# Deeper load ring and a two-step lag between scores and finish in the output pass of a graph attention kernel

A Trainium2 kernel in raw Bass, reviewed for correctness before it was run.

## The reference

~~~python
import numpy as np
import jax
import jax.numpy as jnp
def _softmax(x, axis=-1):
    return jax.nn.softmax(x, axis=axis)
def _gelu(x):
    return jax.nn.gelu(x, approximate=True)
def _silu(x):
    return jax.nn.silu(x)
def _sigmoid(x):
    return jax.nn.sigmoid(x)
def _layernorm(x, axis=-1, eps=1e-05):
    m = jnp.mean(x, axis=axis, keepdims=True)
    v = jnp.var(x, axis=axis, keepdims=True)
    return (x - m) / jnp.sqrt(v + eps)
def _scatter_add(tgt, idx, src, axis=0):
    return tgt.at[idx].add(src)
def _segment_sum(src, seg, n):
    return jax.ops.segment_sum(src, seg, n)
kernel_name = 'mk_gnn_preln_d1_gnn_r8_719f78'
def setup_inputs(seed: int=0):
    np.random.seed(seed)
    _w = jnp.asarray
    def _rec_inputs():
        import jax
        import jax.numpy as jnp
        _gk = jax.random.key(seed)
        x = -0.000202 + 1 * jax.random.normal(jax.random.fold_in(_gk, 1), (12500, 128), jnp.float32)
        _s = jax.random.randint(jax.random.fold_in(_gk, 2), (100000,), 0, 12500, jnp.int32)
        _d = jax.random.randint(jax.random.fold_in(_gk, 3), (100000,), 0, 12500, jnp.int32)
        _loop = jnp.arange(12500, dtype=jnp.int32)
        src = jnp.concatenate([_s, _d, _loop])
        dst = jnp.concatenate([_d, _s, _loop])
        _o = jnp.argsort(dst, stable=True)
        src = src[_o]
        dst = dst[_o]
        edge_attr_128 = -8.513e-05 + 0.999844 * jax.random.normal(jax.random.fold_in(_gk, 12), (212500, 128), jnp.float32)
        edge_weight1 = jax.random.uniform(jax.random.fold_in(_gk, 13), (212500, 1), jnp.float32, 0.0, 0.999998)
        return (x, src, dst, edge_attr_128, edge_weight1)
    x, src, dst, edge_attr_128, edge_weight1 = _rec_inputs()
    def _L0_gnn_setup():
        import jax, jax.numpy as jnp
        import numpy as np
        import math
        NUM_HEADS = 8
        HEAD_DIM = 16
        SCALE = 1.0 / math.sqrt(HEAD_DIM)
        def _segment_softmax(logits, seg, num):
            m = jax.ops.segment_max(logits, seg, num_segments=num)
            m = jax.lax.stop_gradient(jnp.where(jnp.isfinite(m), m, 0.0))
            e = jnp.exp(logits - m[seg])
            den = jax.ops.segment_sum(e, seg, num_segments=num)
            den = jnp.where(den == 0, 1.0, den)
            return e / den[seg]
        key = jax.random.key(seed)
        ks = jax.random.split(key, 9)
        N, E, F = (6250, 80000, 128)
        node_h = jax.random.normal(ks[0], (N, F), jnp.float32)
        edge_h = jax.random.normal(ks[1], (E, F), jnp.float32)
        distance = jax.random.uniform(ks[2], (E, 1), jnp.float32, minval=0.1, maxval=1.0)
        src = jax.random.randint(ks[3], (E,), 0, N, jnp.int32)
        dst = jax.random.randint(ks[4], (E,), 0, N, jnp.int32)
        def lin(k):
            kw, kb = jax.random.split(k)
            W = jax.random.normal(kw, (F, F), jnp.float32) / math.sqrt(F)
            b = jax.random.normal(kb, (F,), jnp.float32) * 0.02
            return (W, b)
        Wq, bq = lin(ks[5])
        Wk, bk = lin(ks[6])
        Wv, bv = lin(ks[7])
        Wo, bo = lin(ks[8])
        lam = jnp.array(1.0, jnp.float32)
        return dict(node_h=node_h, edge_h=edge_h, distance=distance, Wq=Wq, bq=bq, Wk=Wk, bk=bk, Wv=Wv, bv=bv, Wo=Wo, bo=bo, lam=lam, src=src, dst=dst)
    _L0_gnn_all = _L0_gnn_setup()
    _L0_gnn_in = {k: v for k, v in _L0_gnn_all.items() if k in ('Wq', 'bq', 'Wk', 'bk', 'Wv', 'bv', 'Wo', 'bo', 'lam')}
    del _L0_gnn_all
    return {'x': x, 'src': src, 'dst': dst, 'edge_attr_128': edge_attr_128, 'edge_weight1': edge_weight1, 'L0_gnn_Wq': _L0_gnn_in['Wq'], 'L0_gnn_bq': _L0_gnn_in['bq'], 'L0_gnn_Wk': _L0_gnn_in['Wk'], 'L0_gnn_bk': _L0_gnn_in['bk'], 'L0_gnn_Wv': _L0_gnn_in['Wv'], 'L0_gnn_bv': _L0_gnn_in['bv'], 'L0_gnn_Wo': _L0_gnn_in['Wo'], 'L0_gnn_bo': _L0_gnn_in['bo'], 'L0_gnn_lam': _L0_gnn_in['lam']}
def reference(x, src, dst, edge_attr_128, edge_weight1, L0_gnn_Wq, L0_gnn_bq, L0_gnn_Wk, L0_gnn_bk, L0_gnn_Wv, L0_gnn_bv, L0_gnn_Wo, L0_gnn_bo, L0_gnn_lam):
    import jax
    import jax.numpy as jnp
    def _L0_gnn_ref(node_h, edge_h, distance, Wq, bq, Wk, bk, Wv, bv, Wo, bo, lam, src, dst):
        import jax, jax.numpy as jnp
        import numpy as np
        import math
        NUM_HEADS = 8
        HEAD_DIM = 16
        SCALE = 1.0 / math.sqrt(HEAD_DIM)
        def _segment_softmax(logits, seg, num):
            m = jax.ops.segment_max(logits, seg, num_segments=num)
            m = jax.lax.stop_gradient(jnp.where(jnp.isfinite(m), m, 0.0))
            e = jnp.exp(logits - m[seg])
            den = jax.ops.segment_sum(e, seg, num_segments=num)
            den = jnp.where(den == 0, 1.0, den)
            return e / den[seg]
        N = node_h.shape[0]
        q = (node_h @ Wq.T + bq).reshape(N, NUM_HEADS, HEAD_DIM)
        k = (edge_h @ Wk.T + bk).reshape(-1, NUM_HEADS, HEAD_DIM)
        v = (node_h @ Wv.T + bv).reshape(N, NUM_HEADS, HEAD_DIM)
        qs, qd = (q[src], q[dst])
        in_m = jnp.sum(qs * k, axis=-1)
        out_m = jnp.sum(qd * k, axis=-1)
        diag_m = jnp.sum(qs * qd, axis=-1)
        att = jnp.power(distance, lam)
        score = (_segment_softmax(in_m * SCALE, dst, N) + _segment_softmax(out_m * SCALE, dst, N) + _segment_softmax(diag_m * SCALE, dst, N)) * att
        h = jax.ops.segment_sum(score[..., None] * v[dst], dst, num_segments=N)
        h = h.reshape(N, NUM_HEADS * HEAD_DIM)
        out = h @ Wo.T + bo
        return jax.nn.leaky_relu(out, negative_slope=0.1)
    h = jnp.maximum(_layernorm(x, axis=-1), 0.0)
    x = x + _L0_gnn_ref(h, edge_attr_128, edge_weight1, L0_gnn_Wq, L0_gnn_bq, L0_gnn_Wk, L0_gnn_bk, L0_gnn_Wv, L0_gnn_bv, L0_gnn_Wo, L0_gnn_bo, L0_gnn_lam, src, dst)
    return x
_drawn_inputs = setup_inputs
def setup_inputs(seed=0):
    import zlib
    import numpy as np
    out = dict(_drawn_inputs(seed))
    spreads = {}
    factors = {'L0_gnn_bq': 40.855, 'L0_gnn_bk': 64.0, 'L0_gnn_bv': 3.508, 'L0_gnn_bo': 5.336}
    for name, (base, spread) in spreads.items():
        noise = np.random.default_rng([zlib.crc32(name.encode()), seed]).standard_normal(out[name].shape)
        drawn = base * np.exp(spread * noise) if base else spread * noise
        out[name] = jnp.asarray(drawn.astype(out[name].dtype))
    for name, factor in factors.items():
        out[name] = (out[name] * factor).astype(out[name].dtype)
    return out
~~~

## The kernel before

This version passed the check below.

Parts that the change does not touch are left out, as marked.

~~~python
import itertools
from contextlib import ExitStack
import concourse.bass as bass
from concourse import mybir
ALU = mybir.AluOpType
ACT = mybir.ActivationFunctionType
AX_X = mybir.AxisListType.X
F32 = mybir.dt.float32
I32 = mybir.dt.int32
BF16 = mybir.dt.bfloat16
P = 128
N, E, F = 12500, 212500, 128
H, D = 8, 16
SCALE = 1.0 / D ** 0.5
EPS = 1e-5
SLOPE = 0.1
NT = -(-N // P)
NPAD = P * NT
HALF = NT // 14
NSTEP = NT // HALF
NCH = -(-E // (P * P))
T = NCH * P
EPAD = P * T
SUP = 16
NSUP = P // SUP
GRP = 4
NG = SUP // GRP
QUAD = 4
RING = 2 * NG
RST = 4
A = 3
CH = A * H
W1 = P + 1
ROW = 3 * CH
BIG = 2.0 ** 100
NN = NT + 1
NCOL = NCH * NSUP
NQUAD = NCOL // QUAD
NGRP = NCOL * NG
LB = 11
NB = NN // LB
TINY = 2.0 ** -63
# ... lines 43 to 46 left out
def gnn_kernel(nc, x, idx, dst_rows, dst_prev, dst_first, tile_first, ea, dist, wqvT, bqv, wkT, bk, woT, bo, lam,
               ident_in, iota_in, ramp_in, node_in, heads_in, out):
    q_tab = nc.dram_tensor("q_tab", (NPAD + P, F), F32, kind="Internal").ap()
    near_tab = nc.dram_tensor("near_tab", (NSUP, NCH, SUP, P), BF16, kind="Internal").ap()
    v_tab = nc.dram_tensor("v_tab", (NPAD, F), F32, kind="Internal").ap()
    pa_tab = nc.dram_tensor("pa_tab", (P, NCH, (A + 1) * W1), F32, kind="Internal").ap()
    state = nc.dram_tensor("state", (EPAD, ROW), F32, kind="Internal").ap()
    x_v = x.rearrange("(p t) f -> p (t f)", p=P)
    q_v = q_tab[0:NPAD, :].rearrange("(p t) f -> p (t f)", p=P)
    v_v = v_tab.rearrange("(p t) f -> p (t f)", p=P)
    out_v = out.rearrange("(p t) f -> p (t f)", p=P)
    state_u = state.rearrange("(u p r) k -> u p r k", p=P, r=SUP)
    with ExitStack() as ctx:
        def sb(name, shape, dt=F32):
            return ctx.enter_context(nc.sbuf_tensor(name, shape, dt))
        def sem(name):
            return ctx.enter_context(nc.semaphore(name))
# ... lines 64 to 95 left out
def node_pass(nc, env):
# ... lines 97 to 100 left out
    rows_i, rows_in, rows_used, idx, idx_sb, idx_in, count = (env[k] for k in (
        "rows_i", "rows_in", "rows_used", "idx", "idx_sb", "idx_in", "count"))
    x_v, q_v, v_v, q_tab, dst_rows, dst_prev, dst_first, near_tab = (env[k] for k in (
        "x_v", "q_v", "v_v", "q_tab", "dst_rows", "dst_prev", "dst_first", "near_tab"))
    NLOAD = 9
    PARTS = (range(0, HALF // 2 + 1), range(HALF // 2 + 1, HALF))
    with ExitStack() as ctx:
        def sb(name, shape, dt=F32):
            return ctx.enter_context(nc.sbuf_tensor(name, shape, dt))
        def psum(name, shape):
            return ctx.enter_context(nc.psum_tensor(name, shape, F32))
        def sem(name):
            return ctx.enter_context(nc.semaphore(name))
        xs = sb("xs", [P, NT, F])
        stats = sb("stats", [P, 2, HALF, 6])
        mv = sb("mv", [P, 2, HALF, 2])
# ... lines 117 to 121 left out
        qs = sb("qs", [P, 2, HALF, F])
        vs = sb("vs", [P, 2, HALF, F])
        hT_ps = psum("hT_ps", [P, 2, 8, P])
        qv_ps = psum("qv_ps", [P, 8, 2 * F])
# ... lines 126 to 194 left out
        def _(sp):
            def load(k, b):
                need(sp, stat_step, k - 1)
                sp.dma_start(xs[:, bass.ds(k * HALF, HALF), :].rearrange("p t f -> p (t f)"),
                             x_v[:, bass.ds(k * HALF * F, HALF * F)]).then_inc(x_in[b], 16)
            def store(k, b):
                sp.wait_ge(qv_copied, 2 * k + 2)
                sp.dma_start(q_v[:, bass.ds(k * HALF * F, HALF * F)], qs[:, b, :, :]).then_inc(q_out[b], 16)
                sp.dma_start(v_v[:, bass.ds(k * HALF * F, HALF * F)], vs[:, b, :, :]).then_inc(q_out[b], 16)
            sp.dma_start(first_i[:, :], dst_first.rearrange("o (p c) -> (o p) c", c=NCH)).then_inc(first_in, 16)
            sp.dma_start(ramp[:, :], env["ramp_in"].to_broadcast([P, P])).then_inc(first_in, 16)
            load(0, 0)
            sp.dma_start(dst_i[:, 0, :], dst_rows.rearrange("(p c) i -> p (c i)", p=P)).then_inc(dst_in, 16)
            load(1, 1)
            load(2, 0)
            load(3, 1)
            sp.dma_start(dst_i[:, 1, :], dst_prev).then_inc(prev_in, 16)
            sp.dma_start(dist_sb[:, :], env["dist"]).then_inc(dist_in, 16)
            load(4, 0)
            for q in range(QUAD):
                sp.dma_start(idx_sb[:, q, :], idx[q]).then_inc(idx_in[q], 16)
            sp.dma_start(bases[:, :], env["tile_first"]).then_inc(bases_in, 16)
            with sp.Fori(0, NSTEP // 2 - 3) as w:
                for b in range(2):
                    load(2 * w + 5 + b, 1 - b)
                    store(2 * w + b, b)
            load(NSTEP - 1, 1)
            for k in range(NSTEP - 6, NSTEP):
                store(k, k % 2)
            sp.wait_ge(zeros_ready, 1)
# ... lines 225 to 237 left out
            for b in range(2):
                sp.wait_ge(q_out[b], 32 * (NSTEP // 2))
            sp.wait_ge(consts, 16 * NLOAD)
            sp.wait_ge(bases_in, 16)
        @block.scalar
        def _(act):
# ... lines 244 to 252 left out
            def spread(k, b):
                act.wait_ge(mv_ready, k + 1)
                nc.scalar.activation(sd[:, bass.ds(k * HALF, HALF)], mv[:, b, :, 1], ACT.Sqrt,
                                     bias=eps_sb[:, 0:1]).then_inc(sd_ready, 1)
            def norm_relu(k, b):
                act.wait_ge(nmr_ready, k + 1)
                for j in range(HALF):
                    n = bass.ds(k * HALF + j, 1)
                    h = nc.scalar.activation(hb[:, b, j, :], xs[:, n, :].rearrange("p o f -> p (o f)"), ACT.Relu,
                                             bias=nmr[:, n], scale=rstd[:, n])
                h.then_inc(h_ready, 1)
# ... lines 264 to 275 left out
            norm_relu(2, 0)
            with act.Fori(1, NSTEP // 2 - 1) as w:
                copy_turned(2 * w - 1, 1)
                spread(2 * w + 2, 0)
# ... lines 280 to 282 left out
                norm_relu(2 * w + 2, 0)
            copy_turned(NSTEP - 3, 1)
            norm_relu(NSTEP - 1, 1)
            copy_turned(NSTEP - 2, 0)
            copy_turned(NSTEP - 1, 1)
            act.wait_ge(clipped_ready, 1)
            nc.scalar.activation(clipped[:, :], clipped[:, :], ACT.Ln).then_inc(ln_ready, 1)
# ... lines 290 to 292 left out
        def _(pe):
# ... lines 294 to 316 left out
            project(0, 0)
            with pe.Fori(1, NSTEP // 2) as w:
                turn(2 * w, 0)
                project(2 * w - 1, 1)
                turn(2 * w + 1, 1)
                project(2 * w, 0)
            project(NSTEP - 1, 1)
        @block.gpsimd
        def _(pool):
            def batch(m):
# ... lines 327 to 329 left out
                for j in range(LB):
                    pool.indirect_dma_start(out=rows_i[:, m % 2, j * P:(j + 1) * P], out_offset=None, in_=dst_rows,
                                            in_offset=bass.IndirectOffsetOnAxis(
                                                ap=tile_i[:, m * LB + j:m * LB + j + 1], axis=0)
                                            ).then_inc(rows_in[m % 2], 16)
# ... lines 335 to 339 left out
        def _(dve):
# ... lines 341 to 367 left out
            def normalise(k, b):
                dve.wait_ge(sd_ready, k + 1)
                n = bass.ds(k * HALF, HALF)
                nc.vector.reciprocal(rstd[:, n], sd[:, n]).then_inc(rstd_ready, 1)
                dve.wait_ge(rstd_ready, k + 1)
                nc.vector.scalar_tensor_tensor(out=nmr[:, n], in0=mv[:, b, :, 0], scalar=-1.0, in1=rstd[:, n],
                                               op0=ALU.mult, op1=ALU.mult).then_inc(nmr_ready, 1)
            def node_stats(k, w, b):
                dve.wait_ge(x_in[b], 16 * (w + 1))
                for j in range(HALF):
                    s = nc.vector.bn_stats(stats[:, b, j, :],
                                           xs[:, bass.ds(k * HALF + j, 1), :].rearrange("p o f -> p (o f)"))
                s.then_inc(stat_step, 1)
                dve.wait_ge(stat_step, k + 1)
# ... lines 382 to 386 left out
            def take_qv(k, w, b):
                need(dve, q_out[b], 32 * w)
                for part, tiles in enumerate(PARTS):
                    dve.wait_ge(qv_ready, 2 * k + 1 + part)
                    j0, j1 = tiles[0], tiles[-1] + 1
                    for o, c0 in ((qs, 0), (vs, F)):
                        c = nc.vector.tensor_tensor(o[:, b, j0:j1, :], qv_ps[:, j0:j1, c0:c0 + F],
                                                    bqv_sb[:, None, c0:c0 + F].to_broadcast([P, j1 - j0, F]),
# ... lines 395 to 453 left out
            pair(0, 2)
            for w in range(1, NSTEP // 2):
                pair(w, min(2, 2 * (NSTEP // 2 - 1 - w) - 1))
                if w == 2:
                    marks()
# ... lines 459 to 463 left out
def edge_pass(nc, env):
# ... lines 465 to 471 left out
    with ExitStack() as ctx:
        def sb(name, shape, dt=F32):
            return ctx.enter_context(nc.sbuf_tensor(name, shape, dt))
        def psum(name, shape):
            return ctx.enter_context(nc.psum_tensor(name, shape, F32))
        def sem(name):
            return ctx.enter_context(nc.semaphore(name))
# ... lines 479 to 563 left out
        def over_units(eng, unit):
            for q in range(QUAD):
                unit(0, q)
            with eng.Fori(1, NQUAD - 1) as h:
                for q in range(QUAD):
                    unit(h, q)
# ... lines 570 to 578 left out
        def _(sp):
            def unit(h, q):
                u = QUAD * h + q
                if not isinstance(h, int) or h > 0:
                    sp.wait_ge(qs_turned, NG * (u - QUAD + 1))
                    sp.dma_start(idx_sb[:, q, :], idx[bass.ds(u, 1), :, :].rearrange("a p n -> (a p) n")
                                 ).then_inc(idx_in[q], 16)
                need(sp, onehot_ready, NG * (u - QUAD + 1))
                sp.dma_start(near_sb[:, q, :, :].rearrange("p m i -> p (m i)"),
                             near_tab[bass.ds(u % NSUP, 1), bass.ds(u // NSUP, 1), :, :].rearrange(
                                 "a c m i -> (a c) (m i)").to_broadcast([P, SUP * P])).then_inc(near_in[q], 16)
                need(sp, k_ready, NG * (u - QUAD + 1))
                sp.dma_start(ea_sb[:, q, :], ea[bass.ds(u, 1), :, :].rearrange("a p n -> (a p) n")
                             ).then_inc(ea_in[q], 16)
                for g in range(NG):
                    r, _ = slot(q, g)
                    _, base = nc.values_load_multi_w_load_instructions(
                        bases[0:1, bass.ds(u * SUP + g * GRP, GRP)], engines=(mybir.EngineType.SP,),
                        min_val=0, max_val=N, skip_runtime_bounds_check_because="dst is a node's number")
                    need(sp, qd_ready, NG * u + g - RING + 1)
                    for j in range(GRP):
                        sp.dma_start(window[:, r, j, :], q_tab[bass.ds(base[j], P), :]).then_inc(window_in[r], 16)
                need(sp, weighted_ready, u - QUAD + 1)
                sp.dma_start(pa_sb[:, q, :, :].rearrange("p k i -> p (k i)"),
                             pa_tab[bass.ds(u % NSUP * SUP, SUP), bass.ds(u // NSUP, 1), :].to_broadcast(
                                 [SUP, H, (A + 1) * W1])).then_inc(pa_in[q], 16)
            over_units(sp, unit)
# ... lines 606 to 611 left out
        def _(pool):
            def unit(h, q):
                u = QUAD * h + q
                pool.wait_ge(idx_in[q], 16 * (h + 1))
                for g in range(NG):
# ... lines 617 to 619 left out
                    for j in range(GRP):
                        pool.indirect_dma_start(
                            out=qsrc[:, r, j, :], out_offset=None, in_=q_tab,
                            in_offset=bass.IndirectOffsetOnAxis(
                                ap=idx_sb[:, q, g * GRP + j:g * GRP + j + 1], axis=0)
                        ).then_inc(q_in[r], 16)
# ... lines 626 to 628 left out
            pool.indirect_dma_start(out=fix[:, :, :].rearrange("p k c -> p (k c)"), out_offset=None, in_=state,
                                    in_offset=bass.IndirectOffsetOnAxis(ap=fix_i[:, 0:1], axis=0)
                                    ).then_inc(fix_in, 16)
            pool.wait_ge(fixed_ready, 1)
            pool.indirect_dma_start(out=state, out_offset=bass.IndirectOffsetOnAxis(ap=fix_i[:, 0:1], axis=0),
                                    in_=fixed[:, :, :].rearrange("p k c -> p (k c)"), in_offset=None
                                    ).then_inc(fix_out, 16)
# ... lines 636 to 717 left out
        def _(act):
# ... lines 719 to 728 left out
            def take_logits(v):
# ... lines 730 to 733 left out
                need(act, held_ready, v - 1)
                nc.scalar.copy(terms[:, 0:3, :, 0], held[:, bass.ds(v % NSUP, 1), :, :].rearrange("p s k a -> p (s k) a")
                               ).then_inc(terms_ready, 1)
            def exps(v, b):
# ... lines 738 to 749 left out
            def hold(v, b):
                nc.scalar.copy(held[:, bass.ds(v % NSUP, 1), :, :].rearrange("p s k a -> p (s k) a"),
                               sums[:, b, :, :, P]).then_inc(held_ready, 1)
            def store(v, b):
                act.wait_ge(rows_ready, 3 * (v + 1))
                act.dma_start(state_u[bass.ds(v, 1), :, :, :].rearrange("u p r k -> (u p) (r k)"),
                              rows[:, b, :, :].rearrange("p r k -> p (r k)")).then_inc(rows_out[b], 16)
            def finish_unit(v, b):
# ... lines 758 to 860 left out
            def join_ends():
                dve.wait_ge(ends_turned, 1)
                nc.vector.tensor_copy(ends[:, 0:3, :], k_ps[0:CH, 0, 0:3 * P].rearrange("p (k n) -> p k n", k=3))
                nc.vector.tensor_copy(ends[:, 3:5, :], qd_ps[0:CH, 0:2 * P].rearrange("p (k n) -> p k n", k=2)
                                      ).then_inc(join_step, 1)
                dve.wait_ge(join_step, 1)
                nc.vector.tensor_tensor_scan(open_[:, 0, 1:W1], ends[:, 3, :], ends[:, 0, :], -BIG, ALU.add, ALU.max
                                             ).then_inc(join_step, 1)
                dve.wait_ge(join_step, 2)
                nc.vector.tensor_tensor(diff[:, 0, :], open_[:, 0, 0:P], ends[:, 3, :], ALU.add
                                        ).then_inc(join_step, 1)
                nc.vector.tensor_tensor(diff[:, 1, :], ends[:, 0, :], open_[:, 0, 1:W1], ALU.subtract)
                dve.wait_ge(join_step, 3)
                nc.vector.tensor_tensor(diff[:, 0, :], diff[:, 0, :], open_[:, 0, 1:W1], ALU.subtract
                                        ).then_inc(diff_ready, 1)
                dve.wait_ge(fac_ready, 1)
                for k in range(2):
                    m = nc.vector.tensor_tensor(scaled[:, k, :], ends[:, 1 + k, :], fac[:, 1, :], ALU.mult)
                m.then_inc(join_step, 1)
                dve.wait_ge(join_step, 4)
                for k in range(2):
                    m = nc.vector.tensor_tensor_scan(open_[:, 1 + k, 1:W1], fac[:, 0, :], scaled[:, k, :], 0.0,
                                                     ALU.mult, ALU.add)
                m.then_inc(join_step, 1)
                dve.wait_ge(join_step, 5)
                nc.vector.tensor_tensor(carry_t[:, 0, :], open_[:, 0, 0:P], ends[:, 4, :], ALU.add
                                        ).then_inc(carry_ready, 1)
                for k in (1, 2):
                    nc.vector.tensor_copy(carry_t[:, k, :], open_[:, k, 0:P]).then_inc(carry_ready, 1)
                dve.wait_ge(carry_turned, 1)
                nc.vector.tensor_copy(carry[:, :, :], qs_ps[:, 0, 0:ROW].rearrange("p (k c) -> p k c", k=3)
                                      ).then_inc(join_step, 1)
            def join_fix():
                dve.wait_ge(join_step, 6)
                dve.wait_ge(fix_in, 16)
                nc.vector.tensor_tensor(best[:, :], carry[:, 0, :], fix[:, 0, :], ALU.max).then_inc(join_step, 1)
                dve.wait_ge(join_step, 7)
                nc.vector.tensor_tensor(cdiff[:, 0, :], carry[:, 0, :], best[:, :], ALU.subtract)
                nc.vector.tensor_tensor(cdiff[:, 1, :], fix[:, 0, :], best[:, :], ALU.subtract
                                        ).then_inc(cdiff_ready, 1)
                dve.wait_ge(cfac_ready, 1)
                for k in range(2):
                    nc.vector.tensor_tensor(part[:, k, 0, :], carry[:, 1 + k, :], cfac[:, 0, :], ALU.mult)
                    m = nc.vector.tensor_tensor(part[:, k, 1, :], fix[:, 1 + k, :], cfac[:, 1, :], ALU.mult)
                m.then_inc(join_step, 1)
                dve.wait_ge(join_step, 8)
                nc.vector.tensor_copy(fixed[:, 0, :], best[:, :])
                nc.vector.tensor_tensor(fixed[:, 1:3, :], part[:, :, 0, :], part[:, :, 1, :], ALU.add
                                        ).then_inc(fixed_ready, 1)
            def place(m0, m1):
                n = [edge_f[:, k, m0:m1] for k in range(8)]
                e_i, low_i, row_i, four_i = (edge_i[:, k, m0:m1] for k in range(4))
                at, low, tile, row, over, four, left, sofar = n
                dve.wait_ge(step, 1)
                nc.vector.tensor_scalar(at, last_f[:, m0 + 1:m1 + 1], -1.0, 0.0, ALU.add, ALU.max
                                        ).then_inc(edge_step, 1)
                dve.wait_ge(edge_step, 1)
                nc.vector.tensor_copy(e_i, at).then_inc(edge_step, 1)
                dve.wait_ge(edge_step, 2)
                nc.vector.tensor_scalar(low_i, e_i, P - 1, None, ALU.bitwise_and).then_inc(edge_step, 1)
                dve.wait_ge(edge_step, 3)
                nc.vector.tensor_copy(low, low_i).then_inc(edge_step, 1)
                dve.wait_ge(edge_step, 4)
                nc.vector.tensor_tensor(tile, at, low, ALU.subtract).then_inc(edge_step, 1)
                dve.wait_ge(edge_step, 5)
                nc.vector.tensor_scalar(row, tile, 1.0 / (P * NCH), 0.5 / NCH - 0.5, ALU.mult, ALU.add
                                        ).then_inc(edge_step, 1)
                dve.wait_ge(edge_step, 6)
                nc.vector.tensor_copy(row_i, row).then_inc(edge_step, 1)
                dve.wait_ge(edge_step, 7)
                nc.vector.tensor_copy(row, row_i).then_inc(edge_step, 1)
                dve.wait_ge(edge_step, 8)
                nc.vector.scalar_tensor_tensor(out=left, in0=row, scalar=-float(T), in1=tile, op0=ALU.mult, op1=ALU.add
                                               ).then_inc(edge_step, 1)
                dve.wait_ge(edge_step, 9)
                nc.vector.tensor_scalar(over, left, float(T), None, ALU.is_ge).then_inc(edge_step, 1)
                dve.wait_ge(edge_step, 10)
                nc.vector.tensor_tensor(row, row, over, ALU.add).then_inc(edge_step, 1)
                nc.vector.scalar_tensor_tensor(out=left, in0=over, scalar=-float(T), in1=left, op0=ALU.mult,
                                               op1=ALU.add).then_inc(edge_step, 1)
                dve.wait_ge(edge_step, 12)
                nc.vector.tensor_copy(row_i, row).then_inc(edge_step, 1)
                dve.wait_ge(edge_step, 13)
                nc.vector.tensor_scalar(four_i, row_i, SUP - 1, None, ALU.bitwise_and).then_inc(edge_step, 1)
                dve.wait_ge(edge_step, 14)
                nc.vector.tensor_copy(four, four_i).then_inc(edge_step, 1)
                dve.wait_ge(edge_step, 15)
                nc.vector.tensor_tensor(sofar, left, row, ALU.add).then_inc(edge_step, 1)
                dve.wait_ge(edge_step, 16)
                nc.vector.tensor_tensor(sofar, sofar, four, ALU.subtract).then_inc(edge_step, 1)
                dve.wait_ge(edge_step, 17)
                nc.vector.scalar_tensor_tensor(out=four, in0=low, scalar=float(SUP), in1=four, op0=ALU.mult,
                                               op1=ALU.add).then_inc(edge_step, 1)
                dve.wait_ge(edge_step, 18)
                nc.vector.scalar_tensor_tensor(out=at, in0=sofar, scalar=float(P), in1=four, op0=ALU.mult, op1=ALU.add
                                               ).then_inc(edge_step, 1)
                dve.wait_ge(edge_step, 19)
                nc.vector.tensor_copy(last_i[:, m0 + 1:m1 + 1], at).then_inc(edge_step, 1)
            for m in range(NB - 2, NB):
                count(dve, m)
            dve.wait_ge(env["rows_used"], NB)
            nc.vector.scalar_tensor_tensor(out=last_f[:, :], in0=tile_f[:, :], scalar=float(P), in1=cnt[:, :],
                                           op0=ALU.mult, op1=ALU.add).then_inc(step, 1)
            dve.wait_ge(step, 1)
            nc.vector.tensor_tensor(has[:, :], last_f[:, 1:NN], last_f[:, 0:NT], ALU.is_gt)
            place(0, NT)
            pick_mask(0, 0, 0)
            pick_mask(0, 0, 1)
            over_units(dve, unit)
            running_max(NCOL - 1, QUAD - 1, NQUAD, 1)
            running_sums(NCOL - 1, QUAD - 1, 1)
            nc.vector.tensor_copy(pens[:, 0, :], whole_pen[:, 0:1].to_broadcast([P, CH])).then_inc(pens_ready, 1)
            nc.vector.tensor_copy(pens[:, 1, :], cont_pen[:, 0:1].to_broadcast([P, CH])).then_inc(pens_ready, 1)
            nc.vector.memset(open_[:, 0, 0:1], -BIG)
            nc.vector.memset(open_[:, 1:3, 0:1], 0.0)
            dve.wait_ge(heads_summed, NGRP)
            join_ends()
            join_fix()
def out_pass(nc, env):
    ident, last_i, has, state, x_v, v_v, out_v = (env[k] for k in (
        "ident", "last_i", "has", "state", "x_v", "v_v", "out_v"))
    with ExitStack() as ctx:
        def sb(name, shape, dt=F32):
            return ctx.enter_context(nc.sbuf_tensor(name, shape, dt))
        def psum(name, shape):
            return ctx.enter_context(nc.psum_tensor(name, shape, F32))
        def sem(name):
            return ctx.enter_context(nc.semaphore(name))
        wo_sb = sb("wo_sb", [P, F])
        bo_sb = sb("bo_sb", [P, F])
        xs = sb("xs2", [P, 2, HALF, F])
        vs = sb("vs2", [P, 2, HALF, F])
        st = sb("st", [P, RST, HALF, 3, CH])
        rden = sb("rden", [P, HALF, CH])
        ratio = sb("ratio", [P, HALF, CH])
        score = sb("score", [P, HALF, H])
        score_m = sb("score_m", [P, HALF, H])
        hv = sb("hv", [P, 2, HALF, F])
        hvT = sb("hvT", [P, 2, HALF, P])
        z = sb("z", [P, HALF, F])
        y = sb("y", [P, HALF, F])
        res = sb("res", [P, 2, HALF, F])
        hT_ps = psum("hT_ps2", [P, 2, 8, P])
        z_ps = psum("z_ps", [P, 2, 8, P])
        wo_in = sem("wo_in")
        in_sem = [sem("in0"), sem("in1")]
        pool_turns = sem("pool_turns2")
        st_in = [sem(f"st_in{r}") for r in range(RST)]
        step = [sem(f"node_step{i}") for i in range(4)]
        hv_ready = sem("hv_ready")
        hvT_ready = sem("hvT_ready")
        hvT_copied = sem("hvT_copied")
        z_ready = sem("z_ready")
        z_step = sem("z_step")
        y_step = sem("y_step")
        res_ready = sem("res_ready")
        res_out = [sem("res_out0"), sem("res_out1")]
        block = ctx.enter_context(nc.Block())
        @block.sync
        def _(sp):
            def load(w):
                for b in range(2):
                    k = 2 * w + b
                    need(sp, res_ready, k - 1)
                    sp.dma_start(xs[:, b, :, :], x_v[:, bass.ds(k * HALF * F, HALF * F)]).then_inc(in_sem[b], 16)
                    sp.dma_start(vs[:, b, :, :], v_v[:, bass.ds(k * HALF * F, HALF * F)]).then_inc(in_sem[b], 16)
            sp.dma_start(wo_sb[:, :], env["woT"]).then_inc(wo_in, 16)
            sp.dma_start(bo_sb[:, :], env["bo"].to_broadcast([P, F])).then_inc(wo_in, 16)
            load(0)
            with sp.Fori(1, NSTEP // 2) as w:
                load(w)
        @block.gpsimd
        def _(pool):
            for k in range(NSTEP):
                need(pool, step[1], k - RST + 1)
                pool.sem_inc(pool_turns, 1)
                for j in range(HALF):
                    at = k * HALF + j + 1
                    pool.indirect_dma_start(out=st[:, k % RST, j, :, :].rearrange("p k c -> p (k c)"), out_offset=None,
                                            in_=state,
                                            in_offset=bass.IndirectOffsetOnAxis(ap=last_i[:, at:at + 1], axis=0)
                                            ).then_inc(st_in[k % RST], 16)
        @block.tensor
        def _(pe):
            def turn(k, b):
                pe.wait_ge(hv_ready, k + 1)
                for j in range(HALF):
                    t = nc.tensor.transpose(hT_ps[:, b, j, :], hv[:, b, j, :], ident[:, :])
                t.then_inc(hvT_ready, 1)
            def project(k, b):
                pe.wait_ge(hvT_copied, k + 1)
                need(pe, z_step, k - 1)
                for j in range(HALF):
                    m = nc.tensor.matmul(z_ps[:, b, j, :], hvT[:, b, j, :], wo_sb[:, :], start=True, stop=True)
                m.then_inc(z_ready, 1)
            pe.wait_ge(wo_in, 32)
            turn(0, 0)
            project(0, 0)
            turn(1, 1)
            project(1, 1)
            with pe.Fori(1, NSTEP // 2) as w:
                for b in range(2):
                    turn(2 * w + b, b)
                    project(2 * w + b, b)
        @block.scalar
        def _(act):
            def copy(k, b):
                act.wait_ge(hvT_ready, k + 1)
                nc.scalar.copy(hvT[:, b, :, :], hT_ps[:, b, 0:HALF, :]).then_inc(hvT_copied, 1)
            def store(k, b):
                act.wait_ge(res_ready, k + 1)
                act.dma_start(out_v[:, bass.ds(k * HALF * F, HALF * F)], res[:, b, :, :]).then_inc(res_out[b], 16)
            copy(0, 0)
            copy(1, 1)
            store(0, 0)
            with act.Fori(1, NSTEP // 2) as w:
                copy(2 * w, 0)
                store(2 * w - 1, 1)
                copy(2 * w + 1, 1)
                store(2 * w, 0)
            store(NSTEP - 1, 1)
            for b in range(2):
                act.wait_ge(res_out[b], 16 * (NSTEP // 2))
        @block.vector
        def _(dve):
            def scores(k, w, b):
                r = k % RST
                dve.wait_ge(st_in[r], 16 * HALF * (k // RST + 1))
                nc.vector.reciprocal(rden[:, :, :], st[:, r, :, 1, :]).then_inc(step[0], 1)
                dve.wait_ge(step[0], k + 1)
                nc.vector.tensor_tensor(ratio[:, :, :], st[:, r, :, 2, :], rden[:, :, :], ALU.mult
                                        ).then_inc(step[1], 1)
                dve.wait_ge(step[1], k + 1)
                nc.vector.tensor_reduce(score[:, :, :], ratio[:, :, :].rearrange("p t (a h) -> p t h a", a=3), AX_X,
                                        ALU.add).then_inc(step[2], 1)
                dve.wait_ge(step[2], k + 1)
                nc.vector.tensor_tensor(score_m[:, :, :], score[:, :, :],
                                        has[:, bass.ds(k * HALF, HALF)].unsqueeze(2).to_broadcast([P, HALF, H]),
                                        ALU.mult).then_inc(step[3], 1)
                dve.wait_ge(step[3], k + 1)
                dve.wait_ge(in_sem[b], 32 * (w + 1))
                nc.vector.tensor_tensor(hv[:, b, :, :].rearrange("p t (h d) -> p (t h) d", h=H),
                                        vs[:, b, :, :].rearrange("p t (h d) -> p (t h) d", h=H),
                                        score_m[:, :, :].rearrange("p t h -> p (t h)").unsqueeze(2).to_broadcast(
                                            [P, HALF * H, D]),
                                        ALU.mult).then_inc(hv_ready, 1)
            def finish(k, w, b):
                dve.wait_ge(z_ready, k + 1)
                nc.vector.tensor_tensor(z[:, :, :], z_ps[:, b, 0:HALF, :],
                                        bo_sb[:, None, :].to_broadcast([P, HALF, F]), ALU.add).then_inc(z_step, 1)
                dve.wait_ge(z_step, k + 1)
                nc.vector.scalar_tensor_tensor(out=y[:, :, :], in0=z[:, :, :], scalar=SLOPE, in1=z[:, :, :],
                                               op0=ALU.mult, op1=ALU.max).then_inc(y_step, 1)
                dve.wait_ge(y_step, k + 1)
                need(dve, res_out[b], 16 * w)
                nc.vector.tensor_tensor(res[:, b, :, :], y[:, :, :], xs[:, b, :, :], ALU.add).then_inc(res_ready, 1)
            dve.wait_ge(wo_in, 32)
            for k in range(NSTEP):
                scores(k, k // 2, k % 2)
                if k > 0:
                    finish(k - 1, (k - 1) // 2, (k - 1) % 2)
            finish(NSTEP - 1, NSTEP // 2 - 1, 1)
def kernel(**inputs):
    import ml_dtypes
    import numpy as np
    import concourse.bacc as bacc
    from concourse.bass_utils import run_bass_kernel_spmd
    def padded(a, rows, value):
        tail = np.full((rows - a.shape[0],) + a.shape[1:], value, a.dtype)
        return np.concatenate([a, tail])
    g = {k: np.asarray(v) for k, v in inputs.items()}
    src = padded(g["src"], EPAD, 0)
    dst = padded(g["dst"], EPAD, N)
    before = np.concatenate([np.full(1, -1, dst.dtype), dst[:-1]])
    at = np.arange(P)
    def by_unit(a):
        return a.reshape((NSUP, GRP, NG, NCH, P) + a.shape[1:])
    ea = by_unit(padded(g["edge_attr_128"], EPAD, 0)).transpose(3, 0, 5, 2, 1, 4)
    arrays = {
        "x": padded(g["x"], NPAD, 0),
        "idx": by_unit(src).transpose(3, 0, 4, 2, 1).reshape(NCOL, P, SUP),
        "dst_rows": dst.reshape(P * NCH, P),
        "dst_prev": before.reshape(P, T),
        "dst_first": dst[::P].reshape(1, T),
        "tile_first": by_unit(dst)[..., 0].transpose(3, 0, 2, 1).reshape(1, T),
        "ea": ea.reshape(NCH * NSUP, F, SUP * P),
        "dist": padded(g["edge_weight1"], EPAD, 1).reshape(P, T),
        "wqvT": np.concatenate([g["L0_gnn_Wq"].T, g["L0_gnn_Wv"].T], axis=1),
        "bqv": np.concatenate([g["L0_gnn_bq"], g["L0_gnn_bv"]]).reshape(1, 2 * F),
        "wkT": g["L0_gnn_Wk"].T,
        "bk": g["L0_gnn_bk"].reshape(F, 1),
        "woT": g["L0_gnn_Wo"].T,
        "bo": g["L0_gnn_bo"].reshape(1, F),
        "lam": g["L0_gnn_lam"].reshape(1, 1),
        "ident": np.eye(P, dtype=np.float32),
        "iota": np.concatenate([np.arange(P)[:, None] * NT + np.arange(-1, NCOL - 1)[None, :],
                                (at // SUP * P * SUP + at % SUP)[:, None]], axis=1).astype(np.float32),
        "ramp": at.astype(np.float32).reshape(1, P),
        "node": at.astype(np.float32).reshape(P, 1),
        "heads": (at[:, None, None] // D + H * np.arange(NG)[None, :, None] == np.arange(2 * SUP)).astype(
            np.float32).reshape(P, NG * 2 * SUP),
    }
    nc = bacc.Bacc("TRN2", target_bir_lowering=False, num_devices=1)
    feeds, args = {}, []
    for name, a in arrays.items():
        a = np.ascontiguousarray(a)
        feeds[f"in_{name}"] = a
        args.append(nc.dram_tensor(f"in_{name}", a.shape, mybir.dt.from_np(a.dtype), kind="ExternalInput").ap())
    args.append(nc.dram_tensor("out_0", (NPAD, F), F32, kind="ExternalOutput").ap())
    gnn_kernel(nc, *args)
    r = run_bass_kernel_spmd(nc, [feeds], core_ids=[0])
    return r.results[0]["out_0"][:N]
~~~

## The change

The output pass gathers per-node softmax state, scales the value rows, projects them through Wo and adds the residual, in 14 steps of 7 node tiles. The change gives the `xs` and `vs` loads four buffers each, in step with the existing four-deep `st` ring, so loads run further ahead of their use. It also lets the Vector engine start the scores of step k before it finishes step k-2, so the transpose, copy and projection of a step are hidden behind more vector work. The load loop becomes a static Python loop, and each step loads `vs` before `xs` because `vs` is needed first.

~~~diff
--- before.py
+++ after.py
@@ -987,10 +987,10 @@
         def sem(name):
             return ctx.enter_context(nc.semaphore(name))
         wo_sb = sb("wo_sb", [P, F])
         bo_sb = sb("bo_sb", [P, F])
-        xs = sb("xs2", [P, 2, HALF, F])
-        vs = sb("vs2", [P, 2, HALF, F])
+        xs = sb("xs2", [P, RST, HALF, F])
+        vs = sb("vs2", [P, RST, HALF, F])
         st = sb("st", [P, RST, HALF, 3, CH])
         rden = sb("rden", [P, HALF, CH])
         ratio = sb("ratio", [P, HALF, CH])
         score = sb("score", [P, HALF, H])
@@ -1002,9 +1002,9 @@
         res = sb("res", [P, 2, HALF, F])
         hT_ps = psum("hT_ps2", [P, 2, 8, P])
         z_ps = psum("z_ps", [P, 2, 8, P])
         wo_in = sem("wo_in")
-        in_sem = [sem("in0"), sem("in1")]
+        in_sem = [sem(f"in{r}") for r in range(RST)]
         pool_turns = sem("pool_turns2")
         st_in = [sem(f"st_in{r}") for r in range(RST)]
         step = [sem(f"node_step{i}") for i in range(4)]
         hv_ready = sem("hv_ready")
@@ -1017,19 +1017,15 @@
         res_out = [sem("res_out0"), sem("res_out1")]
         block = ctx.enter_context(nc.Block())
         @block.sync
         def _(sp):
-            def load(w):
-                for b in range(2):
-                    k = 2 * w + b
-                    need(sp, res_ready, k - 1)
-                    sp.dma_start(xs[:, b, :, :], x_v[:, bass.ds(k * HALF * F, HALF * F)]).then_inc(in_sem[b], 16)
-                    sp.dma_start(vs[:, b, :, :], v_v[:, bass.ds(k * HALF * F, HALF * F)]).then_inc(in_sem[b], 16)
             sp.dma_start(wo_sb[:, :], env["woT"]).then_inc(wo_in, 16)
             sp.dma_start(bo_sb[:, :], env["bo"].to_broadcast([P, F])).then_inc(wo_in, 16)
-            load(0)
-            with sp.Fori(1, NSTEP // 2) as w:
-                load(w)
+            for k in range(NSTEP):
+                r = k % RST
+                need(sp, res_ready, k - RST + 1)
+                sp.dma_start(vs[:, r, :, :], v_v[:, k * HALF * F:(k + 1) * HALF * F]).then_inc(in_sem[r], 16)
+                sp.dma_start(xs[:, r, :, :], x_v[:, k * HALF * F:(k + 1) * HALF * F]).then_inc(in_sem[r], 16)
         @block.gpsimd
         def _(pool):
             for k in range(NSTEP):
                 need(pool, step[1], k - RST + 1)
@@ -1097,11 +1093,12 @@
                 nc.vector.tensor_tensor(score_m[:, :, :], score[:, :, :],
                                         has[:, bass.ds(k * HALF, HALF)].unsqueeze(2).to_broadcast([P, HALF, H]),
                                         ALU.mult).then_inc(step[3], 1)
                 dve.wait_ge(step[3], k + 1)
-                dve.wait_ge(in_sem[b], 32 * (w + 1))
+                need(dve, hvT_ready, k - 1)
+                dve.wait_ge(in_sem[r], 32 * (k // RST + 1))
                 nc.vector.tensor_tensor(hv[:, b, :, :].rearrange("p t (h d) -> p (t h) d", h=H),
-                                        vs[:, b, :, :].rearrange("p t (h d) -> p (t h) d", h=H),
+                                        vs[:, r, :, :].rearrange("p t (h d) -> p (t h) d", h=H),
                                         score_m[:, :, :].rearrange("p t h -> p (t h)").unsqueeze(2).to_broadcast(
                                             [P, HALF * H, D]),
                                         ALU.mult).then_inc(hv_ready, 1)
             def finish(k, w, b):
@@ -1112,15 +1109,16 @@
                 nc.vector.scalar_tensor_tensor(out=y[:, :, :], in0=z[:, :, :], scalar=SLOPE, in1=z[:, :, :],
                                                op0=ALU.mult, op1=ALU.max).then_inc(y_step, 1)
                 dve.wait_ge(y_step, k + 1)
                 need(dve, res_out[b], 16 * w)
-                nc.vector.tensor_tensor(res[:, b, :, :], y[:, :, :], xs[:, b, :, :], ALU.add).then_inc(res_ready, 1)
+                nc.vector.tensor_tensor(res[:, b, :, :], y[:, :, :], xs[:, k % RST, :, :], ALU.add).then_inc(res_ready, 1)
             dve.wait_ge(wo_in, 32)
             for k in range(NSTEP):
                 scores(k, k // 2, k % 2)
-                if k > 0:
-                    finish(k - 1, (k - 1) // 2, (k - 1) % 2)
-            finish(NSTEP - 1, NSTEP // 2 - 1, 1)
+                if k > 1:
+                    finish(k - 2, (k - 2) // 2, k % 2)
+            for k in range(NSTEP - 2, NSTEP):
+                finish(k, k // 2, k % 2)
 def kernel(**inputs):
     import ml_dtypes
     import numpy as np
     import concourse.bacc as bacc
~~~

## The check

The check is the build for the chip, then a run in the instruction-level simulator with its race detector on. The run must end, and the outputs must be finite and agree with the reference within bounds. The ways it can end:

A. it passes
B. a data race: two accesses to the same memory (SBUF, PSUM or DRAM) that nothing orders, a PSUM bank conflict among them
C. a semaphore race: a wait that different increments can meet, or an increment or clear that is not ordered with a wait and can change what the wait sees
D. deadlock or hang: instructions wait on each other for ever, whether the build finds the cycle, the simulator stops, or the run times out
E. NaN or inf turns up in an output or on the way
F. wrong values: finite, but they differ from the reference by more than the check allows
G. a read of memory that was never written or still holds another tile's data, or an access out of bounds
H. the build refuses the kernel: no space, an operand or instruction that the hardware rules do not allow, or a check of the builder such as low-precision accumulation
I. the chip stops the program with an error

## The review, before the run

The constants are NT = 98, HALF = 7, NSTEP = 14 and RST = 4. The Vector order becomes s0, s1, s2, f0, s3, f1, …, s13, f11, f12, f13.

**hv, two buffers.** The old order put finish(k-2) before scores(k), which implied that turn(k-2) had read `hv[:, b]`. That no longer holds, and `need(dve, hvT_ready, k - 1)` replaces it. The value k-1 is reached when the last transpose of turn(k-2) ends. For k = 0 and 1 there is nothing to wait for, and k = 2 waits for 1.

**hvT, two buffers (least trusted).** copy(k) overwrites the buffer that project(k-2) reads. Formerly the Vector engine's `z_ready` wait lay on this path too. Now the order is project(k-2) before turn(k) in the TensorE stream, then `t.then_inc(hvT_ready, 1)`, then `act.wait_ge(hvT_ready, k + 1)`. TensorE matmuls complete in program order, as the Trainium skill's "TensorE: Matmul & The Clock Gate" states. The kernel already trusts this: only the last of seven transposes carries the increment, yet `copy` reads all seven. The order holds.

**hT_ps and z_ps.** turn(k) follows project(k-2), which waited for `hvT_copied` ≥ k-1, so copy(k-2) has read the bank. project(k) waits for `z_step` ≥ k-1, so finish(k-2) has read `z_ps[:, b]`. Each b spans 8·128·4 = 4096 bytes, or two whole banks. Opposite b values therefore share no bank, and the two tensors still fill exactly eight.

**xs and vs, four slots.** Load k waits for `res_ready` ≥ k-3, which is finish(k-4), the last reader of `xs[:, k % RST]`. The `vs` reader in scores(k-4) leads to that finish through hv_ready, TensorE and z_ready. The residual reads `xs[:, k % RST, :, :]`, matching the load. finish(k) needs no load wait of its own, because scores(k) earlier on the same engine waited for both loads.

**in_sem counts.** Each load adds 32 to its slot. Slots 0 and 1 receive four loads, 128 in all, and the last waits (k = 12, 13) ask for 32·4 = 128. Slots 2 and 3 receive three, 96, and k = 10, 11 ask for 96. Load k+4 cannot start until finish(k), after the wait in scores(k), so a later load cannot satisfy an earlier wait.

**st ring.** It is unchanged: gathers wait for `step[1]` ≥ k-3, and both readers in scores(k-4) are done by then.

**res.** finish receives w = (k-2)//2 with b = k % 2, which is the parity of k-2. The closing loop passes k//2 and k % 2. `need(dve, res_out[b], 16 * w)` counts the w earlier stores of that parity.

**Single Vector buffers.** `rden`, `ratio` and `score` are rewritten only after a wait on their reader. `score_m` and `y` are rewritten only after a wait on a Vector instruction that follows their reader: `step[2]` for `score_m`, `z_step` for `y`. The passing version had the same adjacency in s0→s1 and f12→f13.

**Deadlock.**
- scores(k) needs turn(k-2), which lies behind project(k-3). That needs copy(k-3) and finish(k-5), and finish(k-3) already precedes scores(k).
- Load k needs finish(k-4), also earlier.
- finish(k-2) needs project(k-2), which needs copy(k-2) and finish(k-4).
- On ScalarE, store(0) follows copy(0) and copy(1). It needs f0, behind s2, which needs only turn(0).
- In the loop, store(2w-1) needs s(2w+1), which needs turn(2w-1). The required copies 2w-2 and 2w-1 are already issued.
- store(2w) needs s(2w+2), which needs turn(2w), and copy(2w) has been issued.
- The tail f11, f12, f13 serves store(11), store(12) and store(13).

**Space and shapes.** Each ring grows from 7168 to 14336 bytes per partition. The pass's own tensors come to about 68 KB, small against roughly 208 KiB. Two semaphores are added. The Python slices cover the same 896 columns as the old `bass.ds`, and the [P, 7, 128] against [P, 896] pairing was already accepted.

**Numerics.** Operations and operands are the same, only reordered, and `vs` and `xs` are fully loaded before use.

Chances: A 90%, B 4%, C 1%, D 2%, E 0.5%, F 1%, G 0.5%, H 1%, I 0%.

Forecast: A

## The result

The version passed the check. It also gave the right result on a Trainium2 chip.

## An earlier try

An earlier version of this change failed with a data race:

~~~text
RaceCondition: Single-core race (core 0)
WRITE(hv) without proper synchronization with prior op READ(hv) which is PE instruction #6575, but this WRITE is only synchronized with PE instructions through #6574.
Prior Instruction I-7080 :  PE Matmult wait:S[hv_ready]>=1 out=[dt.float32@hT_ps2_set:[[2048, 128], [1, 128]]] in=[dt.float32@ident_set:[[128, 128], [1, 128]], dt.float32@hv_set:[[1792, 128], [1, 128]]] start_tensor_calc=True stop_tensor_calc=True is_transpose=True tile_size=(128, 128) tile_position=(0, 0) 
Current Instruction I-7242 : DVE TensorTensor wait:S[in2]>=32 out=[dt.float32@hv_set:[[1792, 128], [1, 896]]] in=[dt.float32@vs2_set+1792:[[3584, 128], [1, 896]], dt.float32@score_m_set:[[56, 128], [1, 56], [0, 16]]] op=AluOpType.mult  update:S[hv_ready]++1
~~~

From that version to this one:

~~~diff
--- before.py
+++ after.py
@@ -1088,18 +1088,19 @@
                                         ).then_inc(step[1], 1)
                 dve.wait_ge(step[1], k + 1)
                 nc.vector.tensor_reduce(score[:, :, :], ratio[:, :, :].rearrange("p t (a h) -> p t h a", a=3), AX_X,
                                         ALU.add).then_inc(step[2], 1)
                 dve.wait_ge(step[2], k + 1)
                 nc.vector.tensor_tensor(score_m[:, :, :], score[:, :, :],
                                         has[:, bass.ds(k * HALF, HALF)].unsqueeze(2).to_broadcast([P, HALF, H]),
                                         ALU.mult).then_inc(step[3], 1)
                 dve.wait_ge(step[3], k + 1)
+                need(dve, hvT_ready, k - 1)
                 dve.wait_ge(in_sem[r], 32 * (k // RST + 1))
                 nc.vector.tensor_tensor(hv[:, b, :, :].rearrange("p t (h d) -> p (t h) d", h=H),
                                         vs[:, r, :, :].rearrange("p t (h d) -> p (t h) d", h=H),
                                         score_m[:, :, :].rearrange("p t h -> p (t h)").unsqueeze(2).to_broadcast(
                                             [P, HALF * H, D]),
                                         ALU.mult).then_inc(hv_ready, 1)
             def finish(k, w, b):
                 dve.wait_ge(z_ready, k + 1)
                 nc.vector.tensor_tensor(z[:, :, :], z_ps[:, b, 0:HALF, :],
~~~

## Which parts matter

Each of these was run through the same check:

- the change without its part at lines 1006 to 1006 (from `in_sem = [sem("in0"), sem("in1")]`) of the kernel before: was refused by the build ("IndexError: list index out of range /   line 1168, in kernel: gnn_kernel(nc, *args) /   line 95, in gnn_kernel: out_pass(nc, locals())")
- the change without its part at lines 1021 to 1031 (from `def load(w):`) of the kernel before: deadlocked ("DeadlockException: Deadlock detected! / simulate(): machine quiescent with 27 timeline(s) still parked — deadlock: /   core 0 I-6913: parked on SemWait { wait: SyncWait { sync_type: semaphore, id: 224, ant_name: Some("node_step1"), wait_mode: sem_ge_imm, wait_value: Some(4), wait_reg: None }, receive_overhead_ns: 8 }")
- the change without its part at lines 1101 to 1103 (from `dve.wait_ge(in_sem[b], 32 * (w + 1))`) of the kernel before: deadlocked ("DeadlockException: Deadlock detected! / simulate(): machine quiescent with 27 timeline(s) still parked — deadlock: /   core 0 I-6727: parked on SemWait { wait: SyncWait { sync_type: semaphore, id: 233, ant_name: Some("res_ready"), wait_mode: sem_ge_imm, wait_value: Some(1), wait_reg: None }, receive_overhead_ns: 0 }")

## Why

**hv, the place that decided it.** The Vector order is now s0, s1, s2, f0, s3, f1 and so on. Step k overwrites `hv[:, b]`, which the transposes of turn(k-2) read.

In the passing version finish(k-2) came before scores(k). Its `dve.wait_ge(z_ready, k + 1)` stood behind project(k-2), and so behind turn(k-2) in the TensorE stream. With the longer lag the last finish before scores(k) is finish(k-3), and its wait reaches project(k-3), which lies just before turn(k-2). The replacement is `need(dve, hvT_ready, k - 1)`, since the last transpose of turn(k-2) raises `hvT_ready` to k-1.

The earlier try differs from this version by that line alone, and it raced. Its writer waits for `in2` at 32 and reads `vs2_set+1792`. As 2·896 = 1792, that is slot 2 on its first use, k = 2. Its reader waits for `hv_ready` at 1, so it belongs to turn(0). The same argument covers every later k, but the tool names only this trip. A bound one lower would ask for 0 at k = 2 and reopen the gap (not run).

**Load slots against consumers.** Loads go to slot r with `in_sem[r]`. scores(k) waits for `32 * (k // RST + 1)` on that slot and reads `vs[:, r]`. Slots 0 and 1 get four loads, 128 in all. Slots 2 and 3 get three, 96. The last waits ask for exactly these totals. Three runs show that these parts go together.

- With the old two-entry `in_sem`, index 2 does not exist, and the build stops with the IndexError.
- With the old loader, only slots 0 and 1 are signalled. In scores(2), `step[1]` rises to 3 before the wait on `in_sem[2]`, which nothing can meet. The Pool queue reaches k = 7 after k = 6 and asks for `step[1]` at 4, which scores(3) would give. That fits the printed `node_step1` wait.
- With the old consumer lines, scores(2) stands before finish(0) in the Vector order and asks `in_sem[0]` for 64. Load 4, which would bring it, follows loads 0 to 3 on the sync queue and needs `res_ready` at 1 from finish(0). So scores(2) waits for load 4, and load 4 waits for finish(0). The printed `res_ready` wait may be load 4's or that of `store(0, 0)` on ScalarE, which asks for the same value.

That run also lacked the `hvT_ready` wait, but it stopped before saying anything of the race.

The ring depth is tied to the lag as well. With the old bound `need(sp, res_ready, k - 1)`, load 2 waits for finish(0), which now follows scores(2), the user of load 2. Two slots would therefore deadlock even with matching semaphores (not run alone).

**Slot reuse.** Load k waits for finish(k-4), the last reader of its `xs` slot. The `vs` reader, scores(k-4), comes earlier in the chain. A later load cannot fill an earlier count, because it starts only after the finish of the step that waited.

**hvT and the PSUM tiles.** copy(k) overwrites `hvT` after turn(k) signals, and project(k-2) stands before turn(k) on TensorE. project(k) waits for `z_step` at k-1 before reusing its banks, and project(k-2) waited for copy(k-2) before turn(k) reuses `hT_ps`.

**Not settled.** No run removes the order on `hvT`, `z_ps` or `hT_ps`, or the changed `xs` index in finish, by itself. The pass of the whole is the evidence there. The body of `need` is left out above. No time is shown, so whether the deeper ring helps is open.

## On a chip

The race detector and the simulator cover the ordering but leave real timing open, for instance how far the loads and the copies into `hvT` run ahead. Here the result states that the version was also right on a Trainium2 chip. Nothing shown gives the number of chip runs or the speed.

## The review in hindsight

The forecast was right, and the step that decided it was the first. The review saw that "The old order put finish(k-2) before scores(k), which implied that turn(k-2) had read `hv[:, b]`", and checked that the new wait at k-1 restores this. The earlier try confirms that reading: without the line, the detector reports that write against that read at k = 2.

The count of 128 and 96 per slot, and the trip-by-trip walk for deadlock, closed the places where two of the left-out runs hung.

One judgement of rank is neither borne out nor refuted by the runs. The review named `hvT` as least trusted, yet its order follows from the TensorE stream, and no run shown faults it. The `hv` wait was the one line whose absence is shown to race. The review also treated ring depth and lag as separate checks. It did not say that the old two-slot loader bound would deadlock under the new lag, although its line "Load k needs finish(k-4), also earlier" contains what is needed to see it.

## What to carry to other kernels

When a consumer stage is moved one step later, list every buffer whose reuse was ordered only by that stage's wait, and give each a wait of its own on the last reader; the earlier try raced on `hv` for want of one. When a ring changes depth, change the semaphore list, the producer's slot and reuse bound, and every consumer's slot and count together: leaving behind the semaphore list, the loader or the lines in scores gave a refused build or a deadlock here, and the `xs` index in finish was not run alone. Then check that the finish which frees a slot stands, in the consumer's own order, before the step that needs the refilled slot.
